# A change to a kernel

A Trainium2 kernel in raw Bass for eight cores. Each change is traced through the code before it is run; then its result is given, and at the end why.

## The inputs

From the reference program:

~~~python
kernel_name = 'mk_recurrent_d1_jaxref_1024_e2ddec'
def setup_inputs(seed: int = 0):
    np.random.seed(seed)
    _w = jnp.asarray
    def _L0_attn_setup():
        import jax, jax.numpy as jnp
        import numpy as np
        D_MODEL = 1024
        N_HEAD = 16
        HEAD_DIM = D_MODEL // N_HEAD
        def _split_heads(x):
            B, L, D = x.shape
            return x.reshape(B, L, N_HEAD, HEAD_DIM).transpose(0, 2, 1, 3)
        key = jax.random.key(seed)
        ks = jax.random.split(key, 11)
        B, L = (1, 2048)
        s = 1.0 / np.sqrt(D_MODEL)
        return {'q': jax.random.normal(ks[0], (B, L, D_MODEL), jnp.float32), 'k': jax.random.normal(ks[1], (B, L, D_MODEL), jnp.float32), 'v': jax.random.normal(ks[2], (B, L, D_MODEL), jnp.float32), 'w_q': jax.random.normal(ks[3], (D_MODEL, D_MODEL), jnp.float32) * s, 'b_q': jax.random.normal(ks[4], (D_MODEL,), jnp.float32) * s, 'w_k': jax.random.normal(ks[5], (D_MODEL, D_MODEL), jnp.float32) * s, 'b_k': jax.random.normal(ks[6], (D_MODEL,), jnp.float32) * s, 'w_v': jax.random.normal(ks[7], (D_MODEL, D_MODEL), jnp.float32) * s, 'b_v': jax.random.normal(ks[8], (D_MODEL,), jnp.float32) * s, 'w_o': jax.random.normal(ks[9], (D_MODEL, D_MODEL), jnp.float32) * s, 'b_o': jax.random.normal(ks[10], (D_MODEL,), jnp.float32) * s}
    _L0_attn_in = _L0_attn_setup()
    def _L0_ffn_setup():
        import jax, jax.numpy as jnp
        import numpy as np
        TOP_K = 8
        CAPACITY = 512
        def _silu(x):
            return x * jax.nn.sigmoid(x)
        key = jax.random.key(seed)
        ks = jax.random.split(key, 7)
        B, S, H, E, I, Is = (2, 1024, 1024, 64, 512, 2048)
        s = 0.05
        return {'hidden_states': jax.random.normal(ks[0], (B, S, H), jnp.float32), 'gate_w': jax.random.normal(ks[1], (H, E), jnp.float32) * s, 'shared_gate_w': jax.random.normal(ks[2], (H, 1), jnp.float32) * s, 'shared_gate_up_w': jax.random.normal(ks[3], (H, 2 * Is), jnp.float32) * s, 'shared_down_w': jax.random.normal(ks[4], (Is, H), jnp.float32) * s, 'expert_gate_up_w': jax.random.normal(ks[5], (E, H, 2 * I), jnp.float32) * s, 'expert_down_w': jax.random.normal(ks[6], (E, I, H), jnp.float32) * s}
    _L0_ffn_in = _L0_ffn_setup()
    _d = {
        "L0_attn_q": _L0_attn_in["q"],
        "L0_attn_k": _L0_attn_in["k"],
        "L0_attn_v": _L0_attn_in["v"],
        "L0_attn_w_q": _L0_attn_in["w_q"],
        "L0_attn_b_q": _L0_attn_in["b_q"],
        "L0_attn_w_k": _L0_attn_in["w_k"],
        "L0_attn_b_k": _L0_attn_in["b_k"],
        "L0_attn_w_v": _L0_attn_in["w_v"],
        "L0_attn_b_v": _L0_attn_in["b_v"],
        "L0_attn_w_o": _L0_attn_in["w_o"],
        "L0_attn_b_o": _L0_attn_in["b_o"],
        "L0_ffn_gate_w": _L0_ffn_in["gate_w"],
        "L0_ffn_shared_gate_w": _L0_ffn_in["shared_gate_w"],
        "L0_ffn_shared_gate_up_w": _L0_ffn_in["shared_gate_up_w"],
        "L0_ffn_shared_down_w": _L0_ffn_in["shared_down_w"],
        "L0_ffn_expert_gate_up_w": _L0_ffn_in["expert_gate_up_w"],
        "L0_ffn_expert_down_w": _L0_ffn_in["expert_down_w"],
    }
    _x0 = _d["L0_attn_q"]
    _d["L0_attn_q"] = jax.random.normal(jax.random.fold_in(jax.random.key(seed), 1), (8, 4096, 1024), dtype=_x0.dtype)
    del _x0
    return _d
~~~

## The kernel

This version passes the check below. Parts that the changes do not touch are left out, as marked.

~~~python
import numpy as np
import ml_dtypes
import concourse.bass as bass
import concourse.mybir as mybir
from concourse.bass import IndirectOffsetOnAxis
from concourse.bass_utils import run_bass_kernel_spmd
F32 = mybir.dt.float32
BF16 = mybir.dt.bfloat16
I32 = mybir.dt.int32
ALU = mybir.AluOpType
AF = mybir.ActivationFunctionType
AXX = mybir.AxisListType.X
D = 1024
T = 32768
TC = 4096
NT = 32
GT = 256
NB = 8
KVL = 2048
NH = 16
# ... lines 21 to 27 stand in the diff
SCRATCH = 16384
EARLY = 12
XW = D // 2 + E
NPB = 6
class Steps:
# ... lines 33 to 37 left out
    def done(self, ins, sem=None):
        sem = self.own if sem is None else sem
        self.counted[sem] = self.counted.get(sem, 0) + 1
        ins.then_inc(sem, 1)
        self.last = (sem, self.counted[sem])
        return self.last
    def settle(self, step=None):
        step = self.last if step is None else step
        if step is not None:
            self.eng.wait_ge(step[0], step[1])
def build_nc():
# ... lines 49 to 68 left out
    d_cm = nc.dram_tensor("cmask", [128, 8], F32, kind="ExternalInput").ap()
    d_am = nc.dram_tensor("amat", [128, 1024], F32, kind="ExternalInput").ap()
    d_out = nc.dram_tensor("out", [TC, D], F32, kind="ExternalOutput").ap()
    d_xn = nc.dram_tensor("xn_scr", [TC + 128, XW], F32, kind="Internal").ap()
    d_xnfm = nc.dram_tensor("xnfm_scr", [D, TC], BF16, kind="Internal").ap()
# ... lines 74 to 80 stand in the diff
    c_id_b = nc.inline_tensor(np.eye(128).astype(ml_dtypes.bfloat16), name="c_id_b")
    c_one_b = nc.inline_tensor(np.ones((128, 128)).astype(ml_dtypes.bfloat16), name="c_one_b")
    c_mean = nc.inline_tensor(np.full((128, 128), 1.0 / D, np.float32), name="c_mean")
    c_tok = nc.inline_tensor((PAY - np.arange(TC)).astype(np.float32).reshape(NT, 128).T.copy(),
                             name="c_tok")
    c_dum = nc.inline_tensor(np.stack([TC + np.arange(128), PAY - TC - np.arange(128)],
                                      axis=1).astype(np.float32), name="c_dum")
    class Alloc:
        def __init__(self, base):
            self.cur = base
        def al(self, name, shape, dtype, align=64):
            itm = {F32: 4, BF16: 2, I32: 4}[dtype]
            per_part = int(np.prod(shape[1:])) * itm
            off = (self.cur + align - 1) // align * align
            self.cur = off + per_part
            return nc.alloc_sbuf_tensor_at(name, list(shape), dtype, offset=off)
    BASE = (nc.sbuf_base + 63) // 64 * 64
    TOP = nc.sbuf_top
    P = Alloc(BASE)
    s_id_f = P.al("s_id_f", [128, 128], F32)
    s_id_b = P.al("s_id_b", [128, 128], BF16)
    s_one_b = P.al("s_one_b", [128, 128], BF16)
# ... lines 103 to 111 left out
    s_dum = P.al("s_dum", [128, 2], F32)
    s_cst = P.al("s_cst", [128, 8], F32)
    s_tokid = P.al("s_tokid", [128, E], I32)
# ... lines 115 to 124 left out
    L_vm = a.al("L_vm", [64, TC], F32)
    s_vm = a.al("s_vm", [64, EARLY // 2 * 128], F32)
    L_a16 = a.al("L_a16", [64, 128], F32)
    L_vld = a.al("L_vld", [128, E], F32)
    L_val = a.al("L_val", [128, E], F32)
    L_tok = a.al("L_tok", [128, E], F32)
# ... lines 131 to 158 left out
    R_v2 = [a.al(f"R_v2{i}", [128, E], F32) for i in range(2)]
# ... lines 160 to 173 stand in the diff
    A_brep = a.al("A_brep", [128, D], F32)
# ... lines 175 to 190 stand in the diff
    a = Alloc(G_base)
# ... lines 192 to 234 left out
    pbC = nc.alloc_psum_tensor("pbC", [128, 512], F32)
    pbD = nc.alloc_psum_tensor("pbD", [128, 512], F32)
    pbE = nc.alloc_psum_tensor("pbE", [128, 512], F32)
    pbF = nc.alloc_psum_tensor("pbF", [128, 512], F32)
    pb = [pbA[:, 0:512], pbA[:, 512:1024], pbB[:, 0:512], pbB[:, 512:1024],
          pbC[:], pbD[:]]
# ... lines 241 to 246 left out
    def sem(name):
        if name not in named:
            named[name] = spare.pop() if spare else nc.alloc_semaphore(name)
        return named[name]
# ... lines 251 to 268 left out
    with nc.Block() as block:
        @block.sync
        def _(sp):
# ... lines 272 to 274 left out
            sp.dma_start(out=s_id_f[:], in_=c_id_f.ap()).then_inc(cst_ld, 16)
            sp.dma_start(out=s_id_b[:], in_=c_id_b.ap()).then_inc(cst_ld, 16)
            sp.dma_start(out=s_one_b[:], in_=c_one_b.ap()).then_inc(cst_ld, 16)
            sp.dma_start(out=s_tok[:], in_=c_tok.ap()).then_inc(cst_ld, 16)
            sp.dma_start(out=s_dum[:], in_=c_dum.ap()).then_inc(cst_ld, 16)
# ... lines 280 to 328 left out
    def stage_route(tag, b_lo, b_hi, tiles, vm):
# ... lines 330 to 358 left out
        with nc.Block() as block:
# ... lines 360 to 455 left out
            def _(act):
                for s in range(last + 1):
# ... lines 458 to 463 left out
                    if s < tiles:
# ... lines 465 to 470 left out
                        act.activation(out=s_rstd[:, s:s + 1], in_=R_lnt[s % 2][:], func=AF.Exp,
                                       scale=-0.5).then_inc(rstd, 1)
# ... lines 473 to 479 left out
                    if s >= 3 and s % 2 == 1 and (s - 3) // 2 < ng:
# ... lines 481 to 485 left out
                        act.activation(out=R_ex[g % 2][:], in_=R_uo[g % 2][:], func=AF.Exp,
                                       bias=R_nmx[g % 2][:], scale=s_rstd[:, j:j + 1]).then_inc(ex, 1)
# ... lines 488 to 499 left out
            def _(vector):
                dv = Steps(vector, dv_own)
                for s in range(last + 1):
# ... lines 503 to 546 left out
                    if route and o % 2 == 1:
# ... lines 548 to 558 left out
                        dv.done(vector.tensor_reduce(out=R_uo[q][:],
                                                     in_=R_sel8[:].rearrange("p (r e) -> p e r", r=8),
                                                     axis=AXX, op=ALU.add))
# ... lines 562 to 572 left out
                    if s >= 3 and s % 2 == 1 and (s - 3) // 2 < ng:
# ... lines 574 to 598 left out
                        dv.done(vector.reciprocal(out=R_inv[q][:], in_=R_sum[q][:]))
                        dv.settle()
                        if g >= 2:
                            vector.wait_ge(w_st[q], 16 * (g // 2))
                        dv.done(vector.scalar_tensor_tensor(
# ... lines 604 to 610 stand in the diff
        rem_dv = sem(tag + "_rem_dv")
        rem_pe = sem(tag + "_rem_pe")
        vm_st = sem(tag + "_vm_st")
        with nc.Block() as block:
            if first:
                @block.sync
                def _(sp):
                    sp.wait_ge(rem_dv, 1)
                    sp.dma_start(out=d_vm, in_=vm).then_inc(vm_st, 16)
                    sp.wait_ge(vm_st, 16)
# ... lines 621 to 627 stand in the diff
                              L_one[:], start=True, stop=True).then_inc(rem_pe, 1)
# ... lines 629 to 638 stand in the diff
                if first:
                    dv.settle()
                    dv.done(vector.memset(L_one[:], 1.0))
                    dv.done(vector.tensor_reduce(out=L_rem[:], in_=vm, axis=AXX, op=ALU.max))
                    dv.settle()
# ... lines 644 to 657 stand in the diff
                    dv.settle()
                    dv.done(vector.tensor_scalar(out=L_min[:], in0=L_min[:], scalar1=CAP - 0.5,
                                                 scalar2=None, op0=ALU.is_lt))
                    dv.settle()
# ... lines 662 to 667 left out
    def stage_experts(tag):
# ... lines 669 to 681 left out
        with nc.Block() as block:
            @block.gpsimd
            def _(pool):
                pool.wait_ge(y_zeroed, 16 * (TC // 128 + 1))
                for e in range(E + 3):
                    if e < E:
# ... lines 688 to 691 left out
                        pool.indirect_dma_start(
                            out=C_eb[p][:], out_offset=None, in_=d_xn[:, :],
                            in_offset=IndirectOffsetOnAxis(ap=s_tokid[:, e:e + 1], axis=0)).then_inc(gather[p], 16)
# ... lines 695 to 704 left out
                    if e >= 3:
# ... lines 706 to 709 left out
                        pool.indirect_dma_start(
                            out=d_yacc[:, :],
                            out_offset=IndirectOffsetOnAxis(ap=s_tokid[:, o:o + 1], axis=0),
                            in_=C_ebo[o % 2][:], in_offset=None, compute_op=ALU.add).then_inc(sc[o % 2], 16)
# ... lines 714 to 767 left out
            def _(act):
                for e in range(E):
# ... lines 770 to 772 left out
                    act.copy(out=C_ebt[e % 2][:], in_=pbh[0][0:128, 0:1024]).then_inc(tp_cp, 1)
# ... lines 774 to 778 left out
            def _(vector):
                for e in range(E + 2):
                    if e >= 2:
# ... lines 782 to 789 left out
                        vector.tensor_scalar(out=C_ebo[o % 2][:, 512:1024], in0=pb[3][0:128, 0:512],
                                             scalar1=w, scalar2=None, op0=ALU.mult).then_inc(out_dv, 1)
# ... lines 792 to 797 left out
                    if e < E:
                        vector.wait_ge(si, e + 1)
                        if e >= 2:
                            vector.wait_ge(at_pe, e - 1)
# ... lines 802 to 808 stand in the diff
    x_gu_ld = [sem(f"x_gu_ld{i}") for i in range(2)]
# ... lines 810 to 817 stand in the diff
                       .rearrange("(p a) n -> p a n", p=128)).then_inc(x_gu_ld[e % 2], 16)
# ... lines 819 to 822 left out
    NP = NH // 2
# ... lines 824 to 840 stand in the diff
            def weights(dst, src, done):
                pool.dma_start(out=dst[:].rearrange("p (c n) -> p c n", c=8),
                               in_=src.rearrange("(p c) n -> p c n", p=128)).then_inc(done, 16)
            weights(A_w[0], d_wk, w_ld[0])
# ... lines 845 to 871 stand in the diff
                        m = b * 8 + oc
                        sp.wait_ge(q_dv, m + 1)
                        sp.dma_start(out=d_qs[m * 128:(m + 1) * 128, :],
                                     in_=A_qo[m % 4][:]).then_inc(q_st[m % 4], 16)
            for m in range(56, 64):
                sp.wait_ge(q_dv, m + 1)
                sp.dma_start(out=d_qs[m * 128:(m + 1) * 128, :],
                             in_=A_qo[m % 4][:]).then_inc(q_st[m % 4], 16)
            for i in range(4):
                sp.wait_ge(q_st[i], 16 * 16)
# ... lines 882 to 892 stand in the diff
                    if m >= 4:
# ... lines 894 to 903 left out
                    bank = pb[m % 4]
                    for i in range(8):
# ... lines 906 to 908 left out
                        else:
                            mm = pe.matmul(bank[0:128, 0:512],
                                           src[:, i * 512 + (g // 2) * 128:i * 512 + (g // 2 + 1) * 128],
                                           A_w[1][:, i * D + (g % 2) * 512:i * D + (g % 2 + 1) * 512],
                                           start=(i == 0), stop=(i == 7))
                    mm.then_inc(kvq_pe, 1)
        @block.scalar
# ... lines 916 to 922 stand in the diff
        def _(vector):
            for m in range(128):
                if m < 32 or m >= 64 or m % 2:
                    vector.wait_ge(kvq_pe, m + 1)
                if m < 32:
                    sl, oc = m // 8, m % 8
                    vector.tensor_scalar(out=A_kh[oc][:, sl * 512:(sl + 1) * 512], in0=pb[m % 4][0:128, 0:512],
                                         scalar1=s_bk[:, oc:oc + 1], scalar2=None, op0=ALU.add).then_inc(k_dv, 1)
# ... lines 931 to 937 stand in the diff
                    if q >= 4:
                        vector.wait_ge(q_st[q % 4], 16 * (q // 4))
                    vector.tensor_scalar(out=A_qo[q % 4][:], in0=pb[m % 4][0:128, 0:512],
                                         scalar1=s_bq[:, q % 8:q % 8 + 1], scalar2=None, op0=ALU.add).then_inc(q_dv, 1)
            vector.wait_ge(k_dv, 32)
            vector.wait_ge(v_dv, 16)
    NS = NB * NP
# ... lines 945 to 959 left out
    ex_act = sem("at_ex_act")
# ... lines 961 to 970 stand in the diff
    s_st = [sem("at_s_st0"), sem("at_s_st1")]
    x_tp = sem("x_tp")
    x_ebt = sem("x_ebt")
    x_gate = sem("x_gate")
    x_up = sem("x_up")
    x_th = sem("x_th")
    x_t1 = sem("x_t1")
    x_act = sem("x_act")
    x_at = sem("x_at")
    x_actT = sem("x_actT")
    x_dn = sem("x_dn")
    x_out = sem("x_out")
    x_add = [sem("x_add0"), sem("x_add1")]
    x_own = sem("x_own")
    fil = [pbE[:], pbF[:]]
    OP0 = 9
    LAST = NS + OP0
# ... lines 988 to 993 stand in the diff
                if e + 2 < E:
# ... lines 995 to 998 left out
                pool.wait_ge(x_out, 2 * (e + 1))
                if e + 3 < E:
                    expert_rows(pool, e + 3)
                if e:
# ... lines 1003 to 1010 stand in the diff
            for i in range(2):
                pool.wait_ge(x_gu_ld[i], 16 * (E // 2))
                pool.wait_ge(x_dw_ld[i], 16 * (E // 2))
                pool.wait_ge(x_add[i], 16 * (E // 2))
        @block.sync
        def _(sp):
            sp.dma_start(out=A_brep[:], in_=d_bo.broadcast_to([128, D])).then_inc(bo_ld, 16)
            for n in range(2):
                sp.dma_start(out=A_q[n][:], in_=d_qs[n * 128:(n + 1) * 128, :]).then_inc(at_q_ld[n], 16)
            for n in range(LAST + 1):
# ... lines 1021 to 1031 left out
                if 1 <= n <= NS:
                    o = n - 1
# ... lines 1034 to 1054 stand in the diff
                act.wait_ge(sc_pe, g + 1)
                if g >= NPB:
                    act.wait_ge(av_pe, av_index[((g - NPB) // 16, (g - NPB) % 16)] + 1)
                act.activation(out=A_P[g % NPB][:], in_=(pbA if g % 2 == 0 else pbB)[:, 0:1024], func=AF.Exp,
                               scale=0.125).then_inc(ex_act, 1)
                if g % 16 == 3:
                    e = g // 16
# ... lines 1062 to 1068 stand in the diff
                n, k = g // 16, g % 16
                if k == 0:
# ... lines 1071 to 1074 left out
                hp = n % NP
# ... lines 1076 to 1079 left out
            def values(n, k):
                g = 16 * n + k
                hp = n % NP
# ... lines 1083 to 1094 stand in the diff
                if e:
                    pe.wait_ge(x_t1, e)
                if m >= 0:
                    pe.wait_ge(op_dv, m + 1)
# ... lines 1099 to 1107 stand in the diff
                    pe.wait_ge(x_ebt, e + 1)
                    pe.wait_ge(x_gu_ld[e % 2], 16 * (e // 2 + 1))
# ... lines 1110 to 1116 stand in the diff
            def up(e, i0, i1):
# ... lines 1118 to 1124 stand in the diff
            def act_transposed(e):
# ... lines 1126 to 1132 stand in the diff
                    if ns == 0:
                        pe.wait_ge(x_actT, e + 1)
                        pe.wait_ge(x_dw_ld[e % 2], 16 * (e // 2 + 1))
                    elif e + 1 < E:
                        pe.wait_ge(x_ebt, e + 2)
# ... lines 1138 to 1144 stand in the diff
                    mm.then_inc(x_dn, 1)
            def project(n, i0, i1):
                m = n - OP0
# ... lines 1148 to 1154 stand in the diff
                        pe.wait_ge(x_out, 2 * E)
# ... lines 1156 to 1163 left out
            def bias_row(n):
                ns = n - 2
                pe.wait_ge(x_t1, n + 1)
# ... lines 1167 to 1198 left out
        def _(vector):
            dv = Steps(vector, x_own)
# ... lines 1201 to 1223 stand in the diff
                vector.wait_ge(op_pe, m + 1)
                if j:
                    vector.wait_ge(s_st[ns], 16 * j)
                dv.done(vector.tensor_tensor(out=A_s[ns][:], in0=fil[n % 2],
                                             in1=A_brep[:, ns * 512:(ns + 1) * 512], op=ALU.add), op_dv)
            def weigh(e, ns):
                vector.wait_ge(x_dn, 2 * e + ns + 1)
# ... lines 1231 to 1243 stand in the diff
            for n in range(LAST):
                if 1 <= n <= NS:
                    release(n - 1)
                if n < E:
# ... lines 1248 to 1263 stand in the diff
                    ns = n - 2
                    vector.wait_ge(brep_pe, ns + 1)
                    vector.wait_ge(bo_ld, 16)
                    dv.done(vector.tensor_tensor(out=A_brep[:, ns * 512:(ns + 1) * 512], in0=fil[n % 2],
                                                 in1=A_brep[:, ns * 512:(ns + 1) * 512], op=ALU.add), brep_dv)
                if n < E:
# ... lines 1270 to 1280 stand in the diff
            dv.settle()
# ... lines 1282 to 1285 left out
    with nc.Block() as block:
        @block.sync
        def _(sp):
            sp.dma_start(out=A_chk[:], in_=d_den).then_inc(chk_ld, 16)
# ... lines 1290 to 1307 left out
    with nc.If(bad > 0):
        borrow_from(["kvq", "x"])
        with nc.Fori(0, NB) as blk:
# ... lines 1311 to 1325 left out
            with nc.Block() as block:
# ... lines 1327 to 1337 left out
                def _(pe):
                    pe.wait_ge(gd_q, 16)
                    for tt in range(4):
                        for h in range(NH):
# ... lines 1342 to 1351 left out
                            for c in range(2):
                                if 2 * n + c >= 2:
                                    pe.wait_ge(gd_tc, 2 * n + c - 1)
                                for k in range(8):
                                    mm = pe.transpose(pbh[c][0:128, k * 128:(k + 1) * 128],
                                                      G_P[:, (c * 8 + k) * 128:(c * 8 + k + 1) * 128], s_id_b[:])
                                mm.then_inc(gd_tp, 1)
                            pe.wait_ge(gd_tc, 2 * (n + 1))
                            if n:
# ... lines 1361 to 1367 stand in the diff
                        pe.wait_ge(gd_tc, 2 * NH * (tt + 1))
                        for i in range(8):
                            mm = pe.transpose(pbh[0][0:128, i * 128:(i + 1) * 128],
                                              G_o[:, i * 128:(i + 1) * 128], s_id_b[:])
# ... lines 1372 to 1393 left out
                def _(vector):
                    dv = Steps(vector, gd_own)
                    for tt in range(4):
                        for h in range(NH):
# ... lines 1398 to 1400 left out
                            for c in range(4):
                                dv.done(vector.tensor_reduce(out=G_m4[:, c:c + 1], in_=pb[c][0:128, 0:512],
                                                             axis=AXX, op=ALU.max))
# ... lines 1404 to 1444 left out
    with nc.If(left > 0):
# ... lines 1446 to 1448 left out
        with nc.Block() as block:
            @block.sync
            def _(sp):
                sp.dma_start(out=L_vm[:, 0:EARLY // 2 * 128], in_=d_vm).then_inc(left_dv, 16)
# ... lines 1453 to 1460 stand in the diff
    wg_ld = sem("wg_ld")
# ... lines 1462 to 1473 left out
    with nc.Block() as block:
        @block.gpsimd
        def _(pool):
# ... lines 1477 to 1480 left out
            for j in range(NT):
# ... lines 1482 to 1485 left out
                pool.tensor_tensor(out=B_out[p][:], in0=B_ffn[p][:], in1=B_x[p][:],
                                   op=ALU.add).then_inc(s_out, 1)
        @block.sync
        def _(sp):
# ... lines 1490 to 1494 left out
            for j in range(NT):
                p = j % 2
                rows = slice(j * 128, (j + 1) * 128)
                if j >= 2:
                    sp.wait_ge(s_out, j - 1)
                sp.dma_start(out=B_x[p][:], in_=d_x_own[rows, :]).then_inc(row_ld[p], 16)
                sp.dma_start(out=B_s[p][:], in_=d_s[rows, :]).then_inc(row_ld[p], 16)
                sp.dma_start(out=B_y[p][:], in_=d_yacc[rows, :]).then_inc(row_ld[p], 16)
# ... lines 1503 to 1566 left out
        def _(vector):
            for b in range(NB):
                for jj in range(16):
# ... lines 1570 to 1573 left out
                    vector.tensor_tensor(out=B_act[jj][:], in0=B_sh[n % 2][:],
                                         in1=pb[(jj % 2) * 2 + 1][0:128, 0:512], op=ALU.mult).then_inc(s_act, 1)
# ... lines 1576 to 1634 left out
~~~

## The check

Each version is built for the chip and then run in the instruction-level simulator with its race detector on. The run must end, and the outputs must be finite and agree with the reference within bounds. A version can fail by a data race, a semaphore race, a deadlock, NaN or inf, wrong values, a read of memory that it has not written, or a refusal by the build. The simulator fills memory that was never written with NaN and refuses most reads of bytes that still belong to an earlier tile.

## Change 1, to the kernel above

~~~diff
--- before.py
+++ after.py
@@ -21,7 +21,7 @@
 E = 64
 K8 = 8
 CAP = 512
-LCAP = 128
+LCAP = 96
 NCORE = 8
 EPS = 1e-5
 PAY = 65536.0
@@ -74,7 +74,6 @@
     d_yacc = nc.dram_tensor("yacc_scr", [TC + 128, D], F32, kind="Internal").ap()
     d_s = nc.dram_tensor("s_scr", [TC, D], F32, kind="Internal").ap()
     d_den = nc.dram_tensor("den_scr", [2 * NB * 8, 512], F32, kind="Internal").ap()
-    d_rec = nc.dram_tensor("rec_scr", [2 * NB * 8, 512], F32, kind="Internal").ap()
     d_vm = nc.dram_tensor("vm_scr", [64, EARLY // 2 * 128], F32, kind="Internal").ap()
     d_qs = nc.dram_tensor("q_scr", [NB * 1024, 512], BF16, kind="Internal").ap()
     c_id_f = nc.inline_tensor(np.eye(128, dtype=np.float32), name="c_id_f")
@@ -160,14 +159,16 @@
     R_top = a.cur
     a = Alloc(ARENA0)
     A_kh = [a.al(f"A_kh{i}", [128, KVL], BF16) for i in range(8)]
-    A_vh = a.al("A_vh", [128, 16 * NH * 65], BF16)
+    A_vh = a.al("A_vh", [128, 16 * NH * 64], BF16)
     A_wgu = [a.al(f"A_wgu{p}", [128, 8 * D], BF16) for p in range(2)]
     A_wd = [a.al(f"A_wd{p}", [128, 4 * D], BF16) for p in range(2)]
-    A_eb = [a.al(f"A_eb{p}", [128, XW], F32) for p in range(3)]
+    A_eb = [a.al(f"A_eb{p}", [128, XW], F32) for p in range(2)]
+    b = Alloc(a.cur)
+    A_qo = [b.al(f"A_qo{i}", [128, 512], BF16) for i in range(4)]
+    A_eb.append(a.al("A_eb2", [128, XW], F32))
     A_base = a.cur
     A_w = [a.al(f"A_w{i}", [128, 8 * D], BF16) for i in range(2)]
-    A_src = [a.al(f"A_src{i}", [128, 8 * 512], BF16) for i in range(5)]
-    A_qo = [a.al(f"A_qo{i}", [128, 512], BF16) for i in range(4)]
+    A_src = [a.al(f"A_src{i}", [128, 8 * 512], BF16) for i in range(4)]
     A12_top = a.cur
     a = Alloc(A_base)
     A_wo = a.al("A_wo", [128, 8 * D], BF16)
@@ -175,16 +176,16 @@
     G_base = a.cur
     A_q = [a.al(f"A_q{i}", [128, 512], BF16) for i in range(3)]
     A_P = [a.al(f"A_P{i}", [128, 1024], BF16) for i in range(NPB)]
-    A_un = [a.al(f"A_un{i}", [65, 512], F32) for i in range(2)]
-    A_den = a.al("A_den", [128, 8], F32)
-    A_rec = a.al("A_rec", [64, 1024], F32)
+    A_un = a.al("A_un", [128, 512], F32)
+    A_den = a.al("A_den", [128, 512], F32)
+    A_rec = a.al("A_rec", [128, 512], F32)
     A_ot = [a.al(f"A_ot{i}", [128, 8 * 512], BF16) for i in range(2)]
     A_s = [a.al(f"A_s{i}", [128, 512], F32) for i in range(2)]
-    A_ebt = a.al("A_ebt", [128, D], BF16)
+    A_ebt = a.al("A_ebt", [128, 8 * LCAP], BF16)
     A_th = a.al("A_th", [128, 512], F32)
     A_t1 = a.al("A_t1", [128, 512], F32)
     A_act = a.al("A_act", [128, 512], BF16)
-    A_actT = a.al("A_actT", [128, 512], BF16)
+    A_actT = a.al("A_actT", [128, 4 * LCAP], BF16)
     A_ebo = [a.al(f"A_ebo{p}", [128, D], F32) for p in range(2)]
     A_bvr = a.al("A_bvr", [128, 8 * 128], BF16)
     A3_top = a.cur
@@ -604,7 +605,7 @@
                             out=R_W[q][:], in0=R_exm[q][:], scalar=R_inv[q][:], in1=R_sel[q][:],
                             op0=ALU.mult, op1=ALU.mult), w_dv)
                 dv.settle()
-    def stage_lists(tag, vm, first):
+    def stage_lists(tag, vm, n, first):
         round_dv = sem(tag + "_round_dv")
         lists = sem(tag + "_lists")
         ids_pe = sem(tag + "_ids_pe")
@@ -621,7 +622,7 @@
             @block.tensor
             def _(pe):
                 pe.wait_ge(lists, 1)
-                pe.transpose(pb[4][0:128, 0:64], L_a16[:], s_id_f[0:64, 0:64]).then_inc(ids_pe, 1)
+                pe.transpose(pb[4][0:n, 0:64], L_a16[:, 0:n], s_id_f[0:64, 0:64]).then_inc(ids_pe, 1)
                 if first:
                     pe.wait_ge(rem_dv, 1)
                     pe.matmul(pb[5][0:1, 0:1], L_rem[:],
@@ -629,10 +630,10 @@
             @block.vector
             def _(vector):
                 dv = Steps(vector, round_dv)
-                for rd in range(LCAP // K8):
+                for rd in range(n // K8):
                     dv.settle()
                     dv.done(vector.max(out=L_a16[:, rd * 8:(rd + 1) * 8], in_=vm),
-                            lists if rd == LCAP // K8 - 1 else None)
+                            lists if rd == n // K8 - 1 else None)
                     dv.settle()
                     dv.done(vector.match_replace(out=vm, in_to_replace=L_a16[:, rd * 8:(rd + 1) * 8],
                                                  in_values=vm, imm_value=0.0))
@@ -644,14 +645,14 @@
                     dv.done(vector.tensor_scalar(out=L_rem[:], in0=L_rem[:], scalar1=0.5, scalar2=None,
                                                  op0=ALU.is_gt), rem_dv)
                 vector.wait_ge(ids_pe, 1)
-                dv.done(vector.tensor_scalar(out=L_vld[:], in0=pb[4][0:128, 0:64], scalar1=0.5,
+                dv.done(vector.tensor_scalar(out=L_vld[0:n, :], in0=pb[4][0:n, 0:64], scalar1=0.5,
                                              scalar2=None, op0=ALU.is_gt))
-                dv.done(vector.tensor_scalar(out=L_val[:], in0=pb[4][0:128, 0:64], scalar1=-1.0,
-                                             scalar2=s_dum[:, 1:2], op0=ALU.mult, op1=ALU.add))
+                dv.done(vector.tensor_scalar(out=L_val[0:n, :], in0=pb[4][0:n, 0:64], scalar1=-1.0,
+                                             scalar2=s_dum[0:n, 1:2], op0=ALU.mult, op1=ALU.add))
                 dv.settle()
-                dv.done(vector.tensor_tensor(out=L_tok[:], in0=L_val[:], in1=L_vld[:], op=ALU.mult))
+                dv.done(vector.tensor_tensor(out=L_tok[0:n, :], in0=L_val[0:n, :], in1=L_vld[0:n, :], op=ALU.mult))
                 dv.settle()
-                dv.done(vector.tensor_scalar(out=s_tokid[:], in0=L_tok[:], scalar1=s_dum[:, 0:1],
+                dv.done(vector.tensor_scalar(out=s_tokid[0:n, :], in0=L_tok[0:n, :], scalar1=s_dum[0:n, 0:1],
                                              scalar2=None, op0=ALU.add))
                 if first:
                     dv.done(vector.tensor_reduce(out=L_min[:], in_=s_T[0:1, :], axis=AXX, op=ALU.min))
@@ -802,7 +803,7 @@
                         vector.tensor_tensor(out=C_act[e % 2][:], in0=C_sh[e % 2][:],
                                              in1=pb[1][0:128, 0:512], op=ALU.mult).then_inc(act_dv, 1)
     stage_route("route", 0, EARLY, NT, s_vm)
-    stage_lists("list", s_vm[:], True)
+    stage_lists("list", s_vm[:], LCAP, True)
     egu_rows = d_egu.rearrange("e d n -> (e d) n")
     edw_rows = d_edw.rearrange("e d n -> (e d) n")
     x_rows = [sem(f"x_rows{i}") for i in range(3)]
@@ -810,8 +811,8 @@
     x_dw_ld = [sem(f"x_dw_ld{i}") for i in range(2)]
     def expert_rows(pool, e):
         pool.indirect_dma_start(
-            out=A_eb[e % 3][:], out_offset=None, in_=d_xn[:, :],
-            in_offset=IndirectOffsetOnAxis(ap=s_tokid[:, e:e + 1], axis=0)).then_inc(x_rows[e % 3], 16)
+            out=A_eb[e % 3][0:LCAP, :], out_offset=None, in_=d_xn[:, :],
+            in_offset=IndirectOffsetOnAxis(ap=s_tokid[0:LCAP, e:e + 1], axis=0)).then_inc(x_rows[e % 3], 16)
     def expert_gate_up(pool, e):
         pool.dma_start(out=A_wgu[e % 2][:].rearrange("p (a n) -> p a n", a=8),
                        in_=egu_rows[e * D:(e + 1) * D, :]
@@ -824,17 +825,16 @@
     kfm3 = d_kfm.rearrange("(p c) t -> p c t", p=128)
     vfm3 = d_vfm.rearrange("(p c) t -> p c t", p=128)
     xnfm3 = d_xnfm.rearrange("(c p) t -> p c t", p=128)
-    vh4 = A_vh[:].rearrange("p (k h c) -> p k h c", k=16, c=65)
+    vh4 = A_vh[:].rearrange("p (k h d) -> p k h d", k=16, h=NH)
     w_ld = [sem("kvq_wk_ld"), sem("kvq_wv_ld"), sem("kvq_wq_ld")]
-    src_ld = [sem(f"kvq_src_ld{i}") for i in range(5)]
-    x_src_ld = [sem(f"kvq_x_src_ld{i}") for i in range(5)]
+    src_ld = [sem(f"kvq_src_ld{i}") for i in range(4)]
+    x_src_ld = [sem(f"kvq_x_src_ld{i}") for i in range(4)]
     kvq_pe = sem("kvq_pe")
     k_dv = sem("kvq_k_dv")
     v_dv = sem("kvq_v_dv")
     v_act = sem("kvq_v_act")
     q_dv = sem("kvq_q_dv")
     q_st = [sem(f"kvq_q_st{i}") for i in range(4)]
-    ones_pool = sem("kvq_ones")
     with nc.Block() as block:
         @block.gpsimd
         def _(pool):
@@ -845,27 +845,24 @@
             for n in range(8):
                 if n == 1:
                     weights(A_w[1], d_wv, w_ld[1])
-                if n >= 5:
-                    pool.wait_ge(kvq_pe, 8 * (n - 4))
+                if n >= 4:
+                    pool.wait_ge(kvq_pe, 8 * (n - 3))
                 src = kfm3[:, :, n * 512:(n + 1) * 512] if n < 4 else vfm3[:, :, (n - 4) * 512:(n - 3) * 512]
-                pool.dma_start(out=A_src[n % 5][:].rearrange("p (c t) -> p c t", c=8),
-                               in_=src).then_inc(src_ld[n % 5], 16)
+                pool.dma_start(out=A_src[n % 4][:].rearrange("p (c t) -> p c t", c=8),
+                               in_=src).then_inc(src_ld[n % 4], 16)
             pool.wait_ge(kvq_pe, 32)
             weights(A_w[0], d_wq, w_ld[2])
             pool.wait_ge(y_zeroed, 16 * (TC // 128 + 1))
-            for e in range(3):
+            for e in range(2):
                 expert_rows(pool, e)
-            for e in range(2):
                 expert_gate_up(pool, e)
                 expert_down(pool, e)
-            pool.memset(vh4[:, :, :, 64:65], 1.0).then_inc(ones_pool, 1)
-            pool.wait_ge(ones_pool, 1)
         @block.sync
         def _(sp):
             for n in range(8, 16):
-                sp.wait_ge(kvq_pe, 8 * (n - 4))
-                sp.dma_start(out=A_src[n % 5][:].rearrange("p (c t) -> p c t", c=8),
-                             in_=xnfm3[:, :, (n - 8) * 512:(n - 7) * 512]).then_inc(x_src_ld[n % 5], 16)
+                sp.wait_ge(kvq_pe, 8 * (n - 3))
+                sp.dma_start(out=A_src[n % 4][:].rearrange("p (c t) -> p c t", c=8),
+                             in_=xnfm3[:, :, (n - 8) * 512:(n - 7) * 512]).then_inc(x_src_ld[n % 4], 16)
                 if n >= 9:
                     b = n - 9
                     for oc in range(8):
@@ -882,11 +879,11 @@
         @block.tensor
         def _(pe):
             for n in range(16):
-                src = A_src[n % 5]
+                src = A_src[n % 4]
                 if n < 8:
-                    pe.wait_ge(src_ld[n % 5], 16 * (n // 5 + 1))
+                    pe.wait_ge(src_ld[n % 4], 16 * (n // 4 + 1))
                 else:
-                    pe.wait_ge(x_src_ld[n % 5], 16 * ((n - 8) // 5 + 1))
+                    pe.wait_ge(x_src_ld[n % 4], 16 * ((n - 8) // 4 + 1))
                 pe.wait_ge(w_ld[0 if n < 4 else 1 if n < 8 else 2], 16)
                 for g in range(8):
                     m = n * 8 + g
@@ -916,7 +913,7 @@
         def _(act):
             for m in range(32, 64, 2):
                 act.wait_ge(kvq_pe, m + 1)
-                act.copy(out=vh4[:, (m - 32) // 2, 0:8, 0:64],
+                act.copy(out=vh4[:, (m - 32) // 2, 0:8, :],
                          in_=pb[m % 4][0:128, 0:512].rearrange("p (h d) -> p h d", h=8)).then_inc(v_act, 1)
             act.wait_ge(v_act, 16)
         @block.vector
@@ -931,7 +928,7 @@
                 elif m < 64:
                     if m % 2 == 0:
                         continue
-                    vector.tensor_copy(out=vh4[:, (m - 32) // 2, 8:16, 0:64],
+                    vector.tensor_copy(out=vh4[:, (m - 32) // 2, 8:16, :],
                                        in_=pb[m % 4][0:128, 0:512].rearrange("p (h d) -> p h d", h=8)).then_inc(v_dv, 1)
                 else:
                     q = m - 64
@@ -961,10 +958,7 @@
     av_pe = sem("at_av_pe")
     un_dv = sem("at_un_dv")
     den_st = sem("at_den_st")
-    den_ld = sem("at_den_ld")
     rec_dv = sem("at_rec_dv")
-    rec_st = sem("at_rec_st")
-    rec_ld = sem("at_rec_ld")
     ot_dv = sem("at_ot_dv")
     op_pe = sem("at_op_pe")
     op_dv = sem("at_op_dv")
@@ -988,6 +982,7 @@
     with nc.Block() as block:
         @block.gpsimd
         def _(pool):
+            expert_rows(pool, 2)
             pool.dma_start(out=A_wo[:].rearrange("p (c n) -> p c n", c=8),
                            in_=d_wo.rearrange("(c p) n -> p c n", p=128)).then_inc(wo_ld, 16)
             for e in range(E):
@@ -1003,8 +998,8 @@
                     pool.wait_ge(x_add[(e - 1) % 2], 16 * ((e - 1) // 2 + 1))
                 pool.indirect_dma_start(
                     out=d_yacc[:, :],
-                    out_offset=IndirectOffsetOnAxis(ap=s_tokid[:, e:e + 1], axis=0),
-                    in_=A_ebo[e % 2][:], in_offset=None, compute_op=ALU.add).then_inc(x_add[e % 2], 16)
+                    out_offset=IndirectOffsetOnAxis(ap=s_tokid[0:LCAP, e:e + 1], axis=0),
+                    in_=A_ebo[e % 2][0:LCAP, :], in_offset=None, compute_op=ALU.add).then_inc(x_add[e % 2], 16)
             pool.wait_ge(wo_ld, 16)
             for i in range(3):
                 pool.wait_ge(x_rows[i], 16 * len(range(i, E, 3)))
@@ -1034,21 +1029,11 @@
                     sp.wait_ge(un_dv, 2 * (o + 1))
                     for i in range(2):
                         sp.dma_start(out=d_den[2 * o + i:2 * o + i + 1, :],
-                                     in_=A_un[i][64:65, :]).then_inc(den_st, 16)
-                    sp.wait_ge(den_st, 32 * (o + 1))
-                    sp.dma_start(out=A_den[:], in_=d_den[2 * o:2 * o + 2, :]
-                                 .rearrange("r (a c) -> (r a) c", c=8)).then_inc(den_ld, 16)
-                    sp.wait_ge(rec_dv, o + 1)
-                    sp.dma_start(out=d_rec[2 * o:2 * o + 2, :].rearrange("r (a c) -> (r a) c", c=8),
-                                 in_=A_den[:]).then_inc(rec_st, 16)
-                    sp.wait_ge(rec_st, 16 * (o + 1))
-                    if o:
-                        sp.wait_ge(ot_dv, 2 * o)
-                    sp.dma_start(out=A_rec[:], in_=d_rec[2 * o:2 * o + 2, :]
-                                 .rearrange("(o r) q -> o (r q)", o=1).broadcast_to([64, 1024])).then_inc(rec_ld, 16)
+                                     in_=A_den[64 * i:64 * i + 1, :]).then_inc(den_st, 16)
             m = LAST - OP0
             for i in range(2):
                 sp.wait_ge(s_st[i], 16 * NT)
+            sp.wait_ge(den_st, 32 * NS)
         @block.scalar
         def _(act):
             for g in range(16 * NS):
@@ -1062,7 +1047,7 @@
                     act.wait_ge(x_gate, e + 1)
                     if e:
                         act.wait_ge(x_t1, e)
-                    act.activation(out=A_th[:], in_=fil[e % 2], func=AF.Tanh, scale=0.5).then_inc(x_th, 1)
+                    act.activation(out=A_th[0:LCAP, :], in_=fil[e % 2][0:LCAP, :], func=AF.Tanh, scale=0.5).then_inc(x_th, 1)
         @block.tensor
         def _(pe):
             def scores(g):
@@ -1083,12 +1068,15 @@
                 pe.wait_ge(ex_act, g + 1)
                 if k == 0 and n:
                     pe.wait_ge(un_dv, 2 * n - 1)
-                pe.matmul(pbC[0:65, :], vh4[:, k, 2 * hp, :], A_P[g % NPB][:, 0:512],
-                          start=(k == 0), stop=(k == 15))
+                for i in range(2):
+                    pe.matmul(pbC[64 * i:64 * i + 64, :], vh4[:, k, 2 * hp + i, :],
+                              A_P[g % NPB][:, 512 * i:512 * i + 512], start=(k == 0), stop=(k == 15))
                 if k == 0 and n:
                     pe.wait_ge(un_dv, 2 * n)
-                pe.matmul(pbD[0:65, :], vh4[:, k, 2 * hp + 1, :], A_P[g % NPB][:, 512:1024],
-                          start=(k == 0), stop=(k == 15)).then_inc(av_pe, 1)
+                for i in range(2):
+                    mm = pe.matmul(pbD[64 * i:64 * i + 64, :], s_one_b[:, 0:64],
+                                   A_P[g % NPB][:, 512 * i:512 * i + 512], start=(k == 0), stop=(k == 15))
+                mm.then_inc(av_pe, 1)
             def rows_transposed(e):
                 pe.wait_ge(x_rows[e % 3], 16 * (e // 3 + 1))
                 m = e - 1 - OP0
@@ -1099,9 +1087,9 @@
                 if 2 <= e - 1 <= 3:
                     pe.wait_ge(brep_dv, e - 2)
                 bank = fil[(e - 1) % 2].bitcast(BF16)
-                rows = A_eb[e % 3][:, 0:D // 2].bitcast(BF16)
+                rows = A_eb[e % 3][0:LCAP, 0:D // 2].bitcast(BF16)
                 for i in range(8):
-                    mm = pe.transpose(bank[:, i * 128:(i + 1) * 128], rows[:, i:D:8], s_id_b[:])
+                    mm = pe.transpose(bank[:, i * LCAP:(i + 1) * LCAP], rows[:, i:D:8], s_id_b[0:LCAP, 0:LCAP])
                 mm.then_inc(x_tp, 1)
             def gate(e, i0, i1):
                 if i0 == 0:
@@ -1110,7 +1098,7 @@
                     if e:
                         pe.wait_ge(x_out, 2 * e - 1)
                 for i in range(i0, i1):
-                    mm = pe.matmul(fil[e % 2], A_ebt[:, i * 128:(i + 1) * 128],
+                    mm = pe.matmul(fil[e % 2][0:LCAP, :], A_ebt[:, i * LCAP:(i + 1) * LCAP],
                                    A_wgu[e % 2][:, i * D:i * D + 512], start=(i == 0), stop=(i == 7))
                 if i1 == 8:
                     mm.then_inc(x_gate, 1)
@@ -1118,7 +1106,7 @@
                 if i0 == 0 and e:
                     pe.wait_ge(x_out, 2 * e)
                 for i in range(i0, i1):
-                    mm = pe.matmul(fil[1 - e % 2], A_ebt[:, i * 128:(i + 1) * 128],
+                    mm = pe.matmul(fil[1 - e % 2][0:LCAP, :], A_ebt[:, i * LCAP:(i + 1) * LCAP],
                                    A_wgu[e % 2][:, i * D + 512:(i + 1) * D], start=(i == 0), stop=(i == 7))
                 if i1 == 8:
                     mm.then_inc(x_up, 1)
@@ -1126,7 +1114,8 @@
                 pe.wait_ge(x_act, e + 1)
                 bank = fil[1 - e % 2].bitcast(BF16)
                 for i in range(4):
-                    mm = pe.transpose(bank[:, i * 128:(i + 1) * 128], A_act[:, i:512:4], s_id_b[:])
+                    mm = pe.transpose(bank[:, i * LCAP:(i + 1) * LCAP], A_act[0:LCAP, i:512:4],
+                                      s_id_b[0:LCAP, 0:LCAP])
                 mm.then_inc(x_at, 1)
             def down(e, ns, i0, i1):
                 if i0 == 0:
@@ -1138,7 +1127,7 @@
                     else:
                         pe.wait_ge(op_dv, e - OP0 + 1)
                 for i in range(i0, i1):
-                    mm = pe.matmul(fil[(1 - e % 2) if ns == 0 else e % 2], A_actT[:, i * 128:(i + 1) * 128],
+                    mm = pe.matmul(fil[(1 - e % 2) if ns == 0 else e % 2][0:LCAP, :], A_actT[:, i * LCAP:(i + 1) * LCAP],
                                    A_wd[e % 2][:, i * D + ns * 512:i * D + (ns + 1) * 512],
                                    start=(i == 0), stop=(i == 3))
                 if i1 == 4:
@@ -1148,7 +1137,7 @@
                 b, tt, ns = m // 8, (m // 2) % 4, m % 2
                 if i0 == 0:
                     if m % 8 == 0:
-                        pe.wait_ge(ot_dv, 2 * NP * (b + 1))
+                        pe.wait_ge(ot_dv, NP * (b + 1))
                     if n < E:
                         pe.wait_ge(x_t1, n + 1)
                     elif n == E:
@@ -1201,23 +1190,20 @@
             def release(n):
                 vector.wait_ge(av_pe, av_index[(n, 15)] + 1)
                 if n:
-                    vector.wait_ge(ot_dv, 2 * n)
+                    vector.wait_ge(ot_dv, n)
                     vector.wait_ge(den_st, 32 * n)
-                dv.done(vector.tensor_copy(out=A_un[0][:], in_=pbC[0:65, :]), un_dv)
-                dv.done(vector.tensor_copy(out=A_un[1][:], in_=pbD[0:65, :]), un_dv)
+                dv.done(vector.tensor_copy(out=A_un[:], in_=pbC[:]), un_dv)
+                dv.done(vector.tensor_copy(out=A_den[:], in_=pbD[:]), un_dv)
             def inverse(n):
-                vector.wait_ge(den_ld, 16 * (n + 1))
-                dv.done(vector.reciprocal(out=A_den[:], in_=A_den[:]), rec_dv)
+                vector.wait_ge(un_dv, 2 * (n + 1))
+                dv.done(vector.reciprocal(out=A_rec[:], in_=A_den[:]), rec_dv)
             def normalise(n):
                 b, hp = n // NP, n % NP
-                vector.wait_ge(rec_ld, 16 * (n + 1))
+                vector.wait_ge(rec_dv, n + 1)
                 if hp == 0 and b >= 2:
                     vector.wait_ge(op_pe, 8 * (b - 1))
-                ot = A_ot[b % 2][:, hp * 512:(hp + 1) * 512]
-                dv.done(vector.tensor_tensor(out=ot[0:64, :], in0=A_un[0][0:64, :], in1=A_rec[:, 0:512],
-                                             op=ALU.mult), ot_dv)
-                dv.done(vector.tensor_tensor(out=ot[64:128, :], in0=A_un[1][0:64, :], in1=A_rec[:, 512:1024],
-                                             op=ALU.mult), ot_dv)
+                dv.done(vector.tensor_tensor(out=A_ot[b % 2][:, hp * 512:(hp + 1) * 512], in0=A_un[:],
+                                             in1=A_rec[:], op=ALU.mult), ot_dv)
             def shift(n):
                 m = n - OP0
                 j, ns = m // 2, m % 2
@@ -1231,13 +1217,14 @@
                 if ns == 0 and e >= 2:
                     vector.wait_ge(x_add[e % 2], 16 * (e // 2))
                 dv.done(vector.tensor_scalar(
-                    out=A_ebo[e % 2][:, ns * 512:(ns + 1) * 512], in0=fil[(1 - e % 2) if ns == 0 else e % 2],
-                    scalar1=A_eb[e % 3][:, D // 2 + e:D // 2 + e + 1], scalar2=None, op0=ALU.mult), x_out)
+                    out=A_ebo[e % 2][0:LCAP, ns * 512:(ns + 1) * 512],
+                    in0=fil[(1 - e % 2) if ns == 0 else e % 2][0:LCAP, :],
+                    scalar1=A_eb[e % 3][0:LCAP, D // 2 + e:D // 2 + e + 1], scalar2=None, op0=ALU.mult), x_out)
             def rows_out(e):
                 vector.wait_ge(x_tp, e + 1)
                 if e:
                     vector.wait_ge(x_up, e)
-                dv.done(vector.tensor_copy(out=A_ebt[:], in_=fil[(e - 1) % 2].bitcast(BF16)), x_ebt)
+                dv.done(vector.tensor_copy(out=A_ebt[:], in_=fil[(e - 1) % 2].bitcast(BF16)[:, 0:8 * LCAP]), x_ebt)
             dv.done(vector.tensor_copy(out=A_bvr[:].rearrange("p (c m) -> p c m", c=8),
                                        in_=s_bvt[:].unsqueeze(2).to_broadcast([128, 8, 128])), bv_dv)
             rows_out(0)
@@ -1248,16 +1235,21 @@
                     vector.wait_ge(x_th, n + 1)
                     if n:
                         dv.settle()
-                    dv.done(vector.scalar_tensor_tensor(out=A_t1[:], in0=A_th[:], scalar=1.0, in1=fil[n % 2],
+                    dv.done(vector.scalar_tensor_tensor(out=A_t1[0:LCAP, :], in0=A_th[0:LCAP, :], scalar=1.0,
+                                                        in1=fil[n % 2][0:LCAP, :],
                                                         op0=ALU.add, op1=ALU.mult), x_t1)
+                if 1 <= n <= NS:
+                    inverse(n - 1)
+                if n < E:
                     vector.wait_ge(x_up, n + 1)
                     if n:
                         vector.wait_ge(x_at, n)
-                    dv.settle()
-                    dv.done(vector.scalar_tensor_tensor(out=A_act[:], in0=A_t1[:], scalar=0.5,
-                                                        in1=fil[1 - n % 2], op0=ALU.mult, op1=ALU.mult), x_act)
+                    vector.wait_ge(x_t1, n + 1)
+                    dv.done(vector.scalar_tensor_tensor(out=A_act[0:LCAP, :], in0=A_t1[0:LCAP, :], scalar=0.5,
+                                                        in1=fil[1 - n % 2][0:LCAP, :], op0=ALU.mult,
+                                                        op1=ALU.mult), x_act)
                 if 1 <= n <= NS:
-                    inverse(n - 1)
+                    normalise(n - 1)
                 if n >= OP0:
                     shift(n)
                 if 2 <= n <= 3:
@@ -1270,11 +1262,9 @@
                     vector.wait_ge(x_at, n + 1)
                     if n:
                         vector.wait_ge(x_dn, 2 * n)
-                    dv.done(vector.tensor_copy(out=A_actT[:], in_=fil[1 - n % 2].bitcast(BF16)[:, 0:512]), x_actT)
+                    dv.done(vector.tensor_copy(out=A_actT[:], in_=fil[1 - n % 2].bitcast(BF16)[:, 0:4 * LCAP]), x_actT)
                     if n + 1 < E:
                         rows_out(n + 1)
-                if 1 <= n <= NS:
-                    normalise(n - 1)
                 if n < E:
                     weigh(n, 0)
                     weigh(n, 1)
@@ -1361,7 +1351,7 @@
                                 pe.wait_ge(gd_o, n)
                             for k in range(16):
                                 mm = pe.matmul(pb[4][0:128, 0:64], G_PT[:, k * 128:(k + 1) * 128],
-                                               vh4[:, k, h, 0:64],
+                                               vh4[:, k, h, :],
                                                start=(k == 0), stop=(k == 15))
                             mm.then_inc(gd_av, 1)
                         pe.wait_ge(gd_o, (tt + 1) * NH)
@@ -1453,8 +1443,8 @@
                 sp.wait_ge(left_dv, 16)
         stage_route("route", EARLY, GT // 4, 0, L_vm)
         clear_stage(["list"])
-        with nc.Fori(0, CAP // LCAP - 1):
-            stage_lists("list", L_vm[:], False)
+        with nc.Fori(0, (CAP - LCAP + 127) // 128):
+            stage_lists("list", L_vm[:], 128, False)
             stage_experts("expert")
             clear_stage(["list", "expert"])
     spare.clear()
~~~

### Trace

1. The diff in order.
- `LCAP` goes from 128 to 96; `d_rec` is removed.
- `A_vh` has 64 columns per head. `A_eb` is built as two tiles plus `A_eb2`. `A_qo` comes from a second allocator `b` based at the same `a.cur`. `A_src` has 4 slots.
- `A_un`, `A_den`, `A_rec` become [128, 512]; `A_ebt` and `A_actT` shrink.
- `stage_lists` takes `n`; its transposes, masks and `s_tokid` use rows 0:n.
- The expert gather and scatter use 96 rows.
- KVQ block: slot counts mod 4, the ones memset removed, `expert_rows(pool, 2)` moved into the attention block.
- Attention: the store/load trip through `d_rec` is removed, AV goes into both halves of `pbC`, and denominators come from `s_one_b` into `pbD`.
- Expert matmuls, transposes and copies are cut to 96.
- The vector order of `inverse` and `normalise` changes.
- The leftover loop runs `(CAP - LCAP + 127) // 128` trips with n = 128.

2. Lists. First pass n = 96: `range(n // K8)` is 12 rounds, filling `L_a16[:, 0:96]`. The last round, rd = 11, carries `lists`. The transpose of [64, 96] gives `pb[4][0:96, 0:64]`, with identity 64 by 64. `s_tokid[0:96]` is written, and the printed attention-stage expert readers take `s_tokid[0:LCAP]`. `stage_experts` reads all 128 rows, but only after `stage_lists(..., 128, False)` has written them. Leftover trips: 543 // 128 = 4, so 96 + 512 = 608 places. Could more than 512 entries be picked up? The extra maxima are zeros if the mask limits each expert, and zeros become dummy rows through `L_vld`; the capacity mask itself is in left-out lines. No fault shows here.

3. `A_src` ring. Load n = 4 waits `kvq_pe` 8, which is the end of n = 0, the previous user of slot 0. Load n = 7 waits 32, the end of n = 3. On sync, n = 8 waits 40, the end of n = 4 (slot 0), and n = 15 waits 96, the end of n = 11. PE counts: n = 7 waits `src_ld[3]` 32, its second load; n = 12 waits `x_src_ld[0]` 32. Could sync block itself? At n = 9 it loads after 48, then waits `q_dv` up to 8, which needs `kvq_pe` 72, and load 8 was already issued. The ring holds.

4. Allocation of `A_qo`, in bytes. Let X be `a.cur` after `A_eb0` and `A_eb1`. `XW = D // 2 + E` = 576, so an fp32 tile takes 2304 bytes, which is 36 × 64. `A_eb2` occupies X to X+2304, and `A_base` is X+2304. `A_w[0]` is the first tile there, X+2304 to X+18688. `b` also starts at X: `A_qo[0]` X to X+1024, `A_qo[1]` to X+2048, `A_qo[2]` to X+3072, `A_qo[3]` to X+4096. X is 64-aligned because every preceding tile in this arena has a size that is a multiple of 64. So 1792 bytes of `A_qo[2]` and `A_qo[3]` lie on `A_w[0]`. `A_qo[2]` covers bytes 0 to 768 of `A_w[0]`, columns 0 to 383 of chunk 0. `A_qo[3]` covers bytes 768 to 1792, columns 384 to 895 of chunk 0.

5. Is `A_w[0]` dead when `A_qo` is used? It holds `wk` for n < 4, and then `weights(A_w[0], d_wq, w_ld[2])` loads `wq` into it. PE waits `w_ld[2]` for n ≥ 8, so the Q projection, m = 64 to 127, takes its weights there. The branch that names the operand is left out, but the only `wq` load goes to this tile. `A_qo` is written in exactly the same span: `vector.tensor_scalar(out=A_qo[q % 4][:], ...)` for q = m − 64. They are live together.

6. Order of the first such writes. q = 2 (m = 66) waits `kvq_pe` 67 and writes columns 0:384 of chunk 0. In block n = 8, groups 0 to 2 have finished with those columns. Output chunk `oc` of Q follows `s_bq[:, q % 8:...]`, so group m = 72 reads columns 0:128 again, now holding Q output. q = 3 (m = 67) waits `kvq_pe` 68 and writes columns 384:896. PE moves to m = 68 straight after incrementing for m = 67; its bank is `pb[0]`, last used by m = 64, so the bank guard needs only `q_dv` 1. That guard does not cover the vector write for m = 67. Group m = 68 reads columns 512:640 of chunk 0, inside the range being written. Does anything order the two? The vector side waits on the end of m = 67 only, and PE waits on the evacuation of m = 64 only. Nothing does. The Trainium skill's architecture page says engines run in parallel and meet only through semaphores, so this is an unordered write and read of the same SBUF bytes.

7. Later in the ring, q = 7 waits for `q_st[3]` 16, which orders the earlier store but not PE's reads of `A_w[0]`. At m = 71 the write again meets following PE groups. Even without a detector the `wq` rows would be destroyed, so values would be wrong too.

8. Moving `expert_rows(pool, 2)` into the attention block avoids a clash of `A_eb2` with `A_qo[0..2]`: sync waits all `q_st[i]` to 256 before the block ends. That covers `A_eb2` only and does not help `A_w[0]`.

9. Attention. `pbC[0:64]` and `pbC[64:128]` are different quadrants, so each `start` clears only its own half, as the PSUM page of the Trainium skill states. `s_one_b[:, 0:64]` gives the column sum on 64 partitions, so `A_den` aligns with `A_un` row for row. `release` waits `ot_dv` n and `den_st` 32n; `inverse` waits `un_dv` 2(n+1), `normalise` waits `rec_dv` n+1. `project` waits `ot_dv` 8(b+1), matching one increment per pair. `A_rec` at n is rewritten after `ot_dv` n. Sound.

10. Expert tiles: eight transposes of 96 columns fill 768 bf16, 1536 bytes, under one bank, and the copy takes `[:, 0:8 * LCAP]`. `A_act` waits `x_t1` n+1, which covers `A_t1`. `weigh` uses rows 0:96 throughout. No fault.

11. Weighing: no printed build-time fault turns up. The first thing met at run time is the overlap of `A_qo[3]` with `A_w[0]`: the vector write at m = 67 and the PE read at m = 68 have no ordering on any schedule. Wrong Q values would follow behind it. The forecast is a data race reported in the KVQ block.

Verdict before the run: it fails with a data race (chance of passing: 4 in 100).

### Result

The version read memory that it had not written, or went out of bounds.

~~~text
RuntimeError: Attempt to read data for sbuf tensor A_w0_149 (id: 112) accessed memory that's potentially conflicting with
  - A_qo3_147 (line 95, 
~~~

## Trying a fix

Steps 4 to 6 of the trace found this: the refused read is of `A_w0`, whose bytes 768 to 1792 also belong to `A_qo3`. The message is cut after its first conflicting tile. `A_qo` needs bytes outside live `wq`; after `A_src`, the space freed by the fifth slot supplies them.

~~~diff
--- before.py
+++ after.py
@@ -164,10 +164,9 @@
     A_wd = [a.al(f"A_wd{p}", [128, 4 * D], BF16) for p in range(2)]
     A_eb = [a.al(f"A_eb{p}", [128, XW], F32) for p in range(2)]
-    b = Alloc(a.cur)
-    A_qo = [b.al(f"A_qo{i}", [128, 512], BF16) for i in range(4)]
     A_eb.append(a.al("A_eb2", [128, XW], F32))
     A_base = a.cur
     A_w = [a.al(f"A_w{i}", [128, 8 * D], BF16) for i in range(2)]
     A_src = [a.al(f"A_src{i}", [128, 8 * 512], BF16) for i in range(4)]
+    A_qo = [a.al(f"A_qo{i}", [128, 512], BF16) for i in range(4)]
     A12_top = a.cur
     a = Alloc(A_base)
~~~

Above `A_base`, two weights, four sources and four `A_qo` tiles take 32768 + 32768 + 4096 = 69632 bytes, below the 80128 of the attention layout, so space should not run out. No wait or count changes. `A_eb2` becomes disjoint from `A_qo`, and its later gather stays safe. The remaining risk is a fault in the new attention, 96-row or leftover paths that the stopped run never reached; their printed counts agree. Chance of passing: 86 in 100.

The patched version passed the check.

The passing run confirms that disjoint bytes for `A_qo` end the refused read, and no second fault showed behind it; the patched version was not run on a chip. The patch cures the fault with no added wait. It gives up the overlay on `A_eb2`. `A_qo[0]` and `A_qo[1]`, 2048 bytes, could have stayed there, with two tiles moved; that split was not run.

## Why change 1 failed

The deciding rule is the check's: most reads of bytes that now belong to another tile are refused, as the read of `A_w0` was. Before the change, `A_qo` came from the same allocator as `A_w` and `A_src`, after both, so one cursor kept them disjoint. The second allocator `b` reserved nothing in `a`, where `A_eb2` alone moved the cursor.

Which group made the refused read is not shown: the printed part of the message gives no reading instruction, and the lines with the Q matmul's operands are left out. By the columns, groups m = 68 to 70 are the first after the write of m = 67 that read inside `A_qo[3]`.

A chip would be harmed. The code stores Q outputs over live `wq` weights that the next token blocks read again, whatever the timing (not run).

The trace in hindsight. Steps 4 and 5 found the true overlap, and their byte counts hold; the patched version passed once it was gone. Step 11 chose the wrong kind of failure: "The forecast is a data race reported in the KVQ block." It assumed that the detector speaks first. The stated check also refuses most reads of bytes that belong to another tile, and no step applied that rule. From m = 72 on, groups reread columns that `A_qo[2]` had overwritten. Such reads are refused even where the write and read are ordered, while the race of step 6 needs its unordered pair.

Step 7 is wrong in saying that at m = 71 "the write again meets following PE groups". Groups m = 72 to 74 read columns 0 to 383, outside `A_qo[3]`. Group m = 75 is the first inside it, and it reuses bank `pb[3]` from m = 71, so its guard likely orders the two (the guard's lines are left out).

To carry over. When a change overlays tiles through a second allocator, add up the overlay's full extent against the bytes reserved under it. If it spills onto a tile that is still read, count an ownership refusal by the checker as well as a race.
